# A change to a kernel

A Trainium2 kernel in raw Bass. Each change is traced through the code before it is run; then its result is given, and at the end why.

## The inputs

From the reference program:

~~~python
kernel_name = 'mk_macaron_d1_jaxref_r8_60652c'
_drawn_inputs = setup_inputs
def setup_inputs(seed: int=0):
    np.random.seed(seed)
    _w = jnp.asarray
    def _L0_attn_setup():
        import jax, jax.numpy as jnp
        import numpy as np
        B, S, D = (4, 256, 128)
        key = jax.random.key(seed)
        k1, k2, k3, k4 = jax.random.split(key, 4)
        x = jax.random.normal(k1, (B, S, D), dtype=jnp.float32)
        Qw = jax.random.normal(k2, (D, D), dtype=jnp.float32) / 40
        Kw = jax.random.normal(k3, (D, D), dtype=jnp.float32) / 40
        Vw = jax.random.normal(k4, (D, D), dtype=jnp.float32) / 40
        return {'x': x, 'Qw': Qw, 'Kw': Kw, 'Vw': Vw}
    _L0_attn_in = _L0_attn_setup()
    def _L0_ffn_setup():
        import jax, jax.numpy as jnp
        import numpy as np
        B, S, D, H, E = (2, 256, 128, 512, 8)
        key = jax.random.key(seed)
        k0, k1, k2, k3 = jax.random.split(key, 4)
        x = jax.random.normal(k0, (B, S, D), dtype=jnp.float32)
        router_w = jax.random.normal(k1, (E, D), dtype=jnp.float32) * 0.02
        w1 = jax.random.normal(k2, (E, D, H), dtype=jnp.float32) * 0.02
        w2 = jax.random.normal(k3, (E, H, D), dtype=jnp.float32) * 0.02
        return {'x': x, 'router_w': router_w, 'w1': w1, 'w2': w2}
    _L0_ffn_in = _L0_ffn_setup()
    _d = {'L0_attn_x': _L0_attn_in['x'], 'L0_attn_Qw': _L0_attn_in['Qw'], 'L0_attn_Kw': _L0_attn_in['Kw'], 'L0_attn_Vw': _L0_attn_in['Vw'], 'L0_ffn_router_w': _L0_ffn_in['router_w'], 'L0_ffn_w1': _L0_ffn_in['w1'], 'L0_ffn_w2': _L0_ffn_in['w2']}
    _x0 = _d['L0_attn_x']
    _d['L0_attn_x'] = jax.random.normal(jax.random.fold_in(jax.random.key(seed), 1), (4, 512, 128), dtype=_x0.dtype)
    del _x0
    return _d
def setup_inputs(seed=0):
    import zlib
    import numpy as np
    out = dict(_drawn_inputs(seed))
    spreads = {}
    factors = {'L0_attn_Qw': 8.0, 'L0_attn_Kw': 8.0}
    for name, (base, spread) in spreads.items():
        noise = np.random.default_rng([zlib.crc32(name.encode()), seed]).standard_normal(out[name].shape)
        drawn = base * np.exp(spread * noise) if base else spread * noise
        out[name] = jnp.asarray(drawn.astype(out[name].dtype))
    for name, factor in factors.items():
        out[name] = (out[name] * factor).astype(out[name].dtype)
    return out
~~~

## The kernel

This version passes the check below.

~~~python
from contextlib import ExitStack
from itertools import chain
import concourse.bass as bass
from concourse import mybir
F32 = mybir.dt.float32
BF16 = mybir.dt.bfloat16
I32 = mybir.dt.int32
ALU = mybir.AluOpType
ACT = mybir.ActivationFunctionType
AX = mybir.AxisListType.X
P = 128
D = 128
H = 512
E = 8
TOP = 2
BATCH, SEQ = 4, 512
TILES = BATCH * SEQ // P
GROUPS = 2
GT = TILES // GROUPS
HALF = GT // 2
HC = H // P
MAX_BLOCKS = (GT * P * TOP + (P - 1) * E) // P
LAG = 3
UNROLL = 4
HEAD = LAG + UNROLL + (MAX_BLOCKS - LAG - UNROLL) % UNROLL
MIDDLE = LAG + (MAX_BLOCKS - LAG) % UNROLL
LONG_HEAD = HEAD + 2 * UNROLL
BLOCKS = GROUPS * MAX_BLOCKS
LN_EPS = 1e-5
TOPK_EPS = 1e-9
SCORE_SCALE = float(D) ** -0.5
MASKED = -3.0e38
RSQRT_MAGIC = float(0x5F3759DF)
NEWTON_STEPS = 3
def macaron(nc, x, q_w, k_w, v_w, router_w, w1, w2, out):
    with ExitStack() as ctx:
        def sb(name, shape, dt=F32):
            return ctx.enter_context(nc.sbuf_tensor(name, shape, dt))
        def sem(name):
            return ctx.enter_context(nc.semaphore(name))
        slots_in = [nc.dram_tensor(f"slots_in{g}", (MAX_BLOCKS * P, D), F32).ap() for g in range(GROUPS)]
        slots_out = [nc.dram_tensor(f"slots_out{g}", (MAX_BLOCKS * P, D), F32).ap() for g in range(GROUPS)]
        ROWS = TOP * GT * P
        final_rows = nc.dram_tensor("final_rows", (ROWS + MAX_BLOCKS * P, D), F32).ap()
        numbered_slots = nc.dram_tensor("numbered_slots", (MAX_BLOCKS * P, D + 1), F32).ap()
        w1_sb, w2_sb = sb("w1_sb", [P, E * H]), sb("w2_sb", [P, E * H])
        qw, kw, vw = sb("qw", [P, D]), sb("kw", [P, D]), sb("vw", [P, D])
        router_rows, router_T = sb("router_rows", [E, D]), sb("router_T", [P, E])
        ident, ident16 = sb("ident", [P, P]), sb("ident16", [P, P], BF16)
        before16 = sb("before16", [P, P], BF16)
        ones16 = sb("ones16", [P, P], BF16)
        causal16 = sb("causal16", [P, P], BF16)
        rev_e = sb("rev_e", [P, E])
        block_floor = sb("block_floor", [P, E, GT])
        block_no = sb("block_no", [1, MAX_BLOCKS, E - 1])
        zeros = sb("zeros", [P, MAX_BLOCKS * D])
        numbered = sb("numbered", [P, MAX_BLOCKS, D + 1])
        xs = sb("xs", [P, TILES, D])
        xn_numbered = [sb(f"xn_numbered{k}", [P, GT, D + 1]) for k in range(TOP)]
        xn = [sb("xn0", [P, GT, D]), xn_numbered[0][:, :, 0:D]]
        stats = [sb(f"stats{g}", [P, GT, 6]) for g in range(GROUPS)]
        moments = sb("moments", [P, TILES, 2])
        var_eps, rstd, newton = sb("var_eps", [P, TILES]), sb("rstd", [P, TILES]), sb("newton", [P, TILES])
        half_bits = sb("half_bits", [P, TILES], I32)
        nT = [sb(f"nT{g}", [P, 2, HALF * P]) for g in range(GROUPS)]
        logit, shifted, expd = sb("logit", [P, GT, E]), sb("shifted", [P, GT, E]), sb("expd", [P, GT, E])
        key, logit2, work = sb("key", [P, GT, E]), sb("logit2", [P, GT, E]), sb("work", [P, GT, E])
        pick1, pick2 = sb("pick1", [P, GT, E]), sb("pick2", [P, GT, E])
        picked16 = sb("picked16", [P, GT, E], BF16)
        top, best = sb("top", [P, GT]), sb("best", [P, GT])
        prob1, prob2, den = sb("prob1", [P, GT]), sb("prob2", [P, GT]), sb("den", [P, GT])
        gate = [sb(f"gate{g}", [P, TOP, GT]) for g in range(GROUPS)]
        over = sb("over", [P, E, GT])
        n_blocks, last_block, first_block = sb("n_blocks", [P, E]), sb("last_block", [P, E]), sb("first_block", [P, E])
        slot = sb("slot", [P, GT, E])
        slot_f = sb("slot_f", [P, TOP, GT])
        slot_of = [sb(f"slot_of{g}", [P, TOP, GT], I32) for g in range(GROUPS)]
        past = sb("past", [1, MAX_BLOCKS, E - 1])
        expert_f = sb("expert_f", [1, MAX_BLOCKS])
        expert_at = sb("expert_at", [1, BLOCKS], I32)
        xb_numbered = [sb(f"xb_numbered{k}", [P, D + 1]) for k in range(UNROLL)]
        xb = [a[:, 0:D] for a in xb_numbered]
        row_of = sb("row_of", [P, MAX_BLOCKS], I32)
        xT = [sb(f"xT{k}", [P, P]) for k in range(UNROLL)]
        w1_block = [sb(f"w1_block{k}", [P, H]) for k in range(2)]
        act = [sb(f"act{k}", [P, H]) for k in range(2)]
        yb = [sb(f"yb{k}", [P, D]) for k in range(UNROLL)]
        y_rows = [sb(f"y_rows{g}", [P, GT, TOP, D]) for g in range(GROUPS)]
        QT, KT = [sb(f"QT{h}", [P, SEQ]) for h in range(2)], [sb(f"KT{h}", [P, SEQ]) for h in range(2)]
        V = [sb(f"V{h}", [P, HALF, D]) for h in range(2)]
        probs = [[sb(f"probs{h}{k}", [P, SEQ]) for k in range(2)] for h in range(2)]
        probs_T = [sb(f"probs_T{h}", [P, SEQ]) for h in range(2)]
        neg_max, exp_bias = sb("neg_max", [P, TILES]), sb("exp_bias", [P, TILES])
        row_sum, row_inv = sb("row_sum", [P, TILES]), sb("row_inv", [P, TILES])
        bank = [ctx.enter_context(nc.psum_tensor(f"bank{k}", [P, 512], F32)) for k in range(8)]
        xT_ps, h_ps, y_ps = bank[0:2], bank[2:4], bank[4:6]
        router_ps, route_ps = bank[6], bank[7]
        logit_ps, rank_ps = route_ps[:, 0:GT * E], route_ps[:, GT * E:2 * GT * E]
        count_ps = route_ps[:, 2 * GT * E:2 * GT * E + E]
        q_ps, k_ps, v_ps = [bank[2], bank[5]], [bank[3], bank[6]], bank[4]
        s_ps, pT_ps, o_ps = [bank[2:4], bank[5:7]], [bank[4], bank[7]], bank[0:2]
        x_in = [[sem(f"x_in{g}{h}") for h in range(2)] for g in range(GROUPS)]
        router_in, attn_w_in, w1_in, w2_in = sem("router_in"), sem("attn_w_in"), sem("w1_in"), sem("w2_in")
        consts, zeros_set = sem("consts"), sem("zeros_set")
        slots_zeroed = [sem(f"slots_zeroed{g}") for g in range(GROUPS)]
        router_T_ps, router_T_sb = sem("router_T_ps"), sem("router_T_sb")
        dve_step = sem("dve_step")
        normed, nT_written, nT_copied = sem("normed"), sem("nT_written"), sem("nT_copied")
        logits_ready = sem("logits_ready")
        shifted_ready, expd_ready = sem("shifted_ready"), sem("expd_ready")
        picked_ready, ranked = sem("picked_ready"), sem("ranked")
        slotted, routed = sem("slotted"), sem("routed")
        numbered_set, slots_numbered = sem("numbered_set"), sem("slots_numbered")
        second_copied, row_known = sem("second_copied"), sem("row_known")
        final_stored = [sem(f"final_stored{k}") for k in range(UNROLL)]
        final_loaded = [sem(f"final_loaded{q}") for q in range(GT // 2)]
        scattered = [sem(f"scattered{g}") for g in range(GROUPS)]
        gathered = [[sem(f"gathered{g}_{t}") for t in range(GT)] for g in range(GROUPS)]
        x_loaded = [sem(f"x_loaded{k}") for k in range(UNROLL)]
        y_stored = [sem(f"y_stored{k}") for k in range(UNROLL)]
        xT_ready, xT_copied = sem("xT_ready"), sem("xT_copied")
        w1_copied = sem("w1_copied")
        h_ready, act_ready = sem("h_ready"), sem("act_ready")
        y_ready, y_copied = sem("y_ready"), sem("y_copied")
        def pair(name):
            return [sem(f"{name}{h}") for h in range(2)]
        q_written, k_written, v_written = pair("q_written"), pair("k_written"), pair("v_written")
        q_copied, k_copied, v_copied = pair("q_copied"), pair("k_copied"), pair("v_copied")
        scored, bias_ready, exped = pair("scored"), pair("bias_ready"), pair("exped")
        pT_written, pT_copied = pair("pT_written"), pair("pT_copied")
        o_written, attended = pair("o_written"), pair("attended")
        counted = sem("counted")
        combined, out_stored = sem("combined"), sem("out_stored")
        block = ctx.enter_context(nc.Block())
        NORM_OF_ROUTE = [0, 1, 3, 5]
        NORM_OF_ATTEND = [2, 4]
        def nT_ps(n, h):
            return bank[6] if n == NORM_OF_ROUTE[3] else bank[h]
        def group_of_norm(n):
            return NORM_OF_ROUTE.index(n) % GROUPS if n in NORM_OF_ROUTE else NORM_OF_ATTEND.index(n)
        TRANSPOSES_BESIDE = 1
        LOGITS_BESIDE = 4
        RANKS_BESIDE = 7
        FIRST_RANKS_BESIDE = 1
        FIRST_COMBINE = MAX_BLOCKS + LAG + UNROLL
        FINAL_PACE = 5
        LAST_GROUP = 2 * BLOCKS - MAX_BLOCKS
        ALONE = 0
        def nth(c, i):
            return c + UNROLL * i
        def uses(c, i):
            return c // UNROLL + 1 + i
        def run_steps(eng, m, step, table=None, head=HEAD, middle=MIDDLE, beside=None, at_switch=None):
            base = m * BLOCKS
            def steps(first, n, i):
                more = []
                if table:
                    regs, lag = table
                    b0, b1 = max(first - lag, 0), min(first + n - lag, BLOCKS)
                    offsets = regs[:max(b1 - b0, 0)]
                    if offsets:
                        eng.load(offsets, expert_at[0:1, bass.ds(b0 + UNROLL * i, b1 - b0)])
                    more = [{b: eng.snap(reg, min_val=0, max_val=(E - 1) * H)
                             for b, reg in zip(range(b0, b1), offsets)}]
                for s in range(first, first + n):
                    last = s - BLOCKS if first >= BLOCKS else -1
                    step([L for L in range(LAG + 1) if last < L <= s], base + s, s, i, *more)
                    if beside and i is ALONE:
                        beside(s)
            def alone(first, end):
                for s in range(first, end, UNROLL):
                    steps(s, min(UNROLL, end - s), ALONE)
            def loop(first, end):
                if first < end:
                    with eng.Fori(0, (end - first) // UNROLL) as i:
                        steps(first, UNROLL, i)
            alone(0, head)
            loop(head, MAX_BLOCKS)
            if at_switch:
                at_switch()
            alone(MAX_BLOCKS, MAX_BLOCKS + middle)
            loop(MAX_BLOCKS + middle, BLOCKS)
            alone(BLOCKS, BLOCKS + LAG)
        @block.sync
        def _(sp):
            x_tiles = x.rearrange("b (t p) d -> p (b t) d", p=P)
            for g in range(GROUPS):
                for h in range(2):
                    t0 = g * GT + h * HALF
                    sp.dma_start(xs[:, t0:t0 + HALF, :], x_tiles[:, t0:t0 + HALF, :]).then_inc(x_in[g][h], 16)
                if g == 0:
                    sp.dma_start(router_rows[:], router_w).then_inc(router_in, 16)
            for e in range(0, E, 2):
                sp.dma_start(w1_sb[:, e * H:(e + 2) * H].rearrange("d (e h) -> d e h", h=H),
                             w1[e:e + 2].rearrange("e d h -> d e h")).then_inc(w1_in, 16)
            for e in range(0, E, 2):
                sp.dma_start(w2_sb[:, e * H:(e + 2) * H].rearrange("p (e c d) -> p e c d", c=HC, d=D),
                             w2[e:e + 2].rearrange("e (c p) d -> p e c d", p=P)).then_inc(w2_in, 16)
            for dst, src in ((qw, q_w), (kw, k_w), (vw, v_w)):
                sp.dma_start(dst[:], src).then_inc(attn_w_in, 16)
            def load(g, b, c, i):
                k = c % UNROLL
                last = c >= LAST_GROUP
                if c >= LAST_GROUP + UNROLL:
                    sp.wait_ge(row_known, c - LAST_GROUP + UNROLL * i - UNROLL + 1)
                elif c >= UNROLL:
                    sp.wait_ge(xT_ready, nth(c, i) - UNROLL + 1)
                here, source = (xb_numbered[k], numbered_slots) if last else (xb[k], slots_in[g])
                sp.dma_start(here[:], source[bass.ds(b * P, P), :]).then_inc(x_loaded[k], 16)
            def store(g, b, c, i):
                k = c % UNROLL
                sp.wait_ge(y_copied, nth(c, i) + 1)
                sp.dma_start(slots_out[g][bass.ds(b * P, P), :], yb[k][:]).then_inc(y_stored[k], 16)
            def expert_phase(m):
                base = m * BLOCKS
                def step(s, i):
                    for b, move in ((s + UNROLL, load), (s - LAG, store)):
                        if move is store and m == 1 and b >= MAX_BLOCKS:
                            continue
                        if 0 <= b < BLOCKS:
                            g = b // MAX_BLOCKS
                            move(g, b - g * MAX_BLOCKS + UNROLL * i, base + b, i)
                def steps(first, end):
                    for s in range(first, end):
                        step(s, ALONE)
                def loop(first, end):
                    with sp.Fori(0, (end - first) // UNROLL) as i:
                        for j in range(UNROLL):
                            step(first + j, i)
                sp.wait_ge(scattered[0], 16 * TOP * GT * (m + 1))
                for b in range(UNROLL):
                    load(0, b, base + b, ALONE)
                steps(0, HEAD)
                loop(HEAD, MAX_BLOCKS - UNROLL)
                sp.wait_ge(scattered[1], 16 * TOP * GT * (m + 1))
                steps(MAX_BLOCKS - UNROLL, MAX_BLOCKS + MIDDLE)
                loop(MAX_BLOCKS + MIDDLE, BLOCKS - UNROLL)
                steps(BLOCKS - UNROLL, BLOCKS + LAG)
            expert_phase(0)
            expert_phase(1)
            o_tiles = out.rearrange("b (t p) d -> p (b t) d", p=P)
            def store_out(t):
                sp.wait_ge(combined, TILES + t + 2)
                sp.dma_start(o_tiles[:, t:t + 2, :], xs[:, t:t + 2, :]).then_inc(out_stored, 16)
            for t in range(0, GT, 2):
                store_out(t)
            for k in range(UNROLL):
                stored = len([b for b in range(MAX_BLOCKS) if b % UNROLL == k])
                sp.wait_ge(final_stored[k], 16 * stored)
            final_tiles = final_rows[0:ROWS, :].rearrange("(p n) d -> p (n d)", p=P)
            for q in range(GT // 2):
                t = slice(2 * q, 2 * q + 2)
                part = slice(2 * q * TOP * D, 2 * (q + 1) * TOP * D)
                sp.dma_start(y_rows[1][:, t].rearrange("p t k d -> p (t k d)"),
                             final_tiles[:, part]).then_inc(final_loaded[q], 16)
            for t in range(GT, TILES, 2):
                store_out(t)
            sp.wait_ge(out_stored, 16 * TILES // 2)
        @block.gpsimd
        def _(pool):
            pool.memset(zeros[:], 0.0).then_inc(zeros_set, 1)
            pool.memset(ident[:], 0.0).then_inc(consts, 1)
            pool.memset(ident16[:], 0.0).then_inc(consts, 1)
            pool.memset(before16[:], 1.0).then_inc(consts, 1)
            pool.memset(ones16[:], 1.0).then_inc(consts, 1)
            pool.memset(causal16[:], 0.0).then_inc(consts, 1)
            pool.wait_ge(consts, 5)
            for m in (ident, ident16):
                pool.affine_select(out=m[:], in_=m[:], compare_op=ALU.not_equal, fill=1.0, base=0,
                                   pattern=[[-1, P]], channel_multiplier=1).then_inc(consts, 1)
            pool.affine_select(out=before16[:], in_=before16[:], compare_op=ALU.is_gt, fill=0.0, base=0,
                               pattern=[[1, P]], channel_multiplier=-1).then_inc(consts, 1)
            pool.affine_select(out=causal16[:], in_=causal16[:], compare_op=ALU.is_ge, fill=MASKED, base=0,
                               pattern=[[-1, P]], channel_multiplier=1).then_inc(consts, 1)
            pool.iota(rev_e[:], [[-1, E]], base=E, channel_multiplier=0,
                      allow_small_or_imprecise_dtypes=True).then_inc(consts, 1)
            pool.iota(block_floor[:], [[0, E], [P, GT]], base=0, channel_multiplier=0,
                      allow_small_or_imprecise_dtypes=True).then_inc(consts, 1)
            pool.iota(block_no[:], [[1, MAX_BLOCKS], [0, E - 1]], base=0, channel_multiplier=0,
                      allow_small_or_imprecise_dtypes=True).then_inc(consts, 1)
            for k in range(TOP):
                pool.iota(xn_numbered[k][:, :, D], [[TOP, GT]], base=k, channel_multiplier=TOP * GT,
                          allow_small_or_imprecise_dtypes=True).then_inc(consts, 1)
            pool.wait_ge(zeros_set, 1)
            for g in range(GROUPS):
                pool.dma_start(slots_in[g].rearrange("(p n) d -> p (n d)", p=P), zeros[:]).then_inc(slots_zeroed[g], 16)
            pool.memset(numbered[:], 0.0).then_inc(numbered_set, 1)
            pool.wait_ge(numbered_set, 1)
            pool.iota(numbered[:, :, D], [[1, MAX_BLOCKS]], base=ROWS, channel_multiplier=MAX_BLOCKS,
                      allow_small_or_imprecise_dtypes=True).then_inc(numbered_set, 1)
            def scatter(r):
                g = r % GROUPS
                if r < GROUPS:
                    pool.wait_ge(slots_zeroed[g], 16)
                pool.wait_ge(slotted, r + 1)
                for t in range(GT):
                    for k in range(TOP):
                        here, rows = slots_in[g], xn[g][:, t, :]
                        if r == 3:
                            here, rows = numbered_slots, xn_numbered[k][:, t, :]
                        pool.indirect_dma_start(
                            here, bass.IndirectOffsetOnAxis(ap=slot_of[g][:, k, t:t + 1], axis=0),
                            rows, None).then_inc(scattered[g], 16)
            def gather(p):
                g = p % GROUPS
                for k in range(UNROLL):
                    done = len([G for G in range((p + 1) * MAX_BLOCKS) if G % UNROLL == k])
                    pool.wait_ge(y_stored[k], 16 * done)
                for t in range(GT):
                    for k in range(TOP):
                        pool.indirect_dma_start(
                            y_rows[g][:, t, k, :], None, slots_out[g],
                            bass.IndirectOffsetOnAxis(ap=slot_of[g][:, k, t:t + 1], axis=0)
                        ).then_inc(gathered[g][t], 16)
                        yield
            def store_final(b):
                G = BLOCKS + MAX_BLOCKS + b
                pool.wait_ge(row_known, b + 1)
                pool.wait_ge(y_copied, G + 1)
                pool.indirect_dma_start(
                    final_rows, bass.IndirectOffsetOnAxis(ap=row_of[:, b:b + 1], axis=0),
                    yb[G % UNROLL][:], None).then_inc(final_stored[b % UNROLL], 16)
            scatter(0)
            scatter(1)
            pool.wait_ge(numbered_set, 2)
            pool.dma_start(numbered_slots.rearrange("(p n) d -> p n d", p=P), numbered[:]).then_inc(slots_numbered, 16)
            for p in range(GROUPS):
                for _ in gather(p):
                    pass
            scatter(2)
            pool.wait_ge(slots_numbered, 16)
            pool.wait_ge(second_copied, GT // 2)
            scatter(3)
            returning = gather(2)
            assert len([b for b in range(MAX_BLOCKS) if b % FINAL_PACE]) >= TOP * GT
            for b in range(MAX_BLOCKS):
                store_final(b)
                if b % FINAL_PACE:
                    next(returning, None)
        @block.scalar
        def _(sc):
            def copy_nT(n, h):
                g, idx = group_of_norm(n), 2 * n + h
                sc.wait_ge(nT_written, idx + 1)
                nc.scalar.copy(nT[g][:, h, :], nT_ps(n, h)[:]).then_inc(nT_copied, 1)
            def exp_logits(r):
                sc.wait_ge(shifted_ready, r + 1)
                nc.scalar.activation(expd[:], shifted[:], ACT.Exp).then_inc(expd_ready, 1)
            offset_regs = [sc.alloc_register(f"offset_act{n}") for n in range(UNROLL)]
            def expert_step(stages, c, s, i, offset):
                if 1 in stages:
                    G, k = nth(c - 1, i), (c - 1) % 2
                    if c - 1 >= 2:
                        sc.wait_ge(h_ready, G - 1)
                    nc.scalar.copy(w1_block[k][:], w1_sb[:, bass.ds(offset[s - 1], H)]).then_inc(w1_copied, 1)
                if 2 in stages:
                    G, k = nth(c - 2, i), (c - 2) % 2
                    sc.wait_ge(h_ready, G + 1)
                    if c - 2 >= 2:
                        sc.wait_ge(y_ready, G - 1)
                    nc.scalar.activation(act[k][:], h_ps[k][:], ACT.Gelu).then_inc(act_ready, 1)
            def expert_phase(m, **beside):
                sc.wait_ge(routed, GROUPS * m + 1)
                run_steps(sc, m, expert_step, table=(offset_regs, 1),
                          at_switch=lambda: sc.wait_ge(routed, GROUPS * (m + 1)), **beside)
            def project(a):
                for h in range(2):
                    sc.wait_ge(q_written[h], a + 1)
                    nc.scalar.copy(QT[h][:], q_ps[h][:]).then_inc(q_copied[h], 1)
                    sc.wait_ge(v_written[h], a + 1)
                    nc.scalar.copy(V[h][:].rearrange("p t d -> p (t d)"), v_ps[:]).then_inc(v_copied[h], 1)
            def attend(a):
                def soften(i, h):
                    n, t, w = HALF * a + i, GT * a + HALF * h + i, (i + 1) * P
                    sc.wait_ge(bias_ready[h], n + 1)
                    if n >= 2:
                        sc.wait_ge(pT_written[h], n - 1)
                    nc.scalar.activation(probs[h][n % 2][:, 0:w], s_ps[h][n % 2][:, 0:w], ACT.Exp,
                                         bias=exp_bias[:, t:t + 1], scale=SCORE_SCALE,
                                         accum_out=row_sum[:, t:t + 1]).then_inc(exped[h], 1)
                def copy_pT(i, h):
                    n, w = HALF * a + i, (i + 1) * P
                    sc.wait_ge(pT_written[h], n + 1)
                    if n:
                        sc.wait_ge(o_written[h], n)
                    nc.scalar.copy(probs_T[h][:, 0:w], pT_ps[h][:, 0:w]).then_inc(pT_copied[h], 1)
                units = [(i, h) for i in range(HALF) for h in range(2)]
                soften(*units[0])
                soften(*units[1])
                for u in range(GT):
                    if u + 2 < GT:
                        soften(*units[u + 2])
                    copy_pT(*units[u])
            def copy_both(n):
                copy_nT(n, 0)
                copy_nT(n, 1)
            sc.wait_ge(router_T_ps, 1)
            nc.scalar.copy(router_T[:], router_ps[:, 0:E]).then_inc(router_T_sb, 1)
            copy_both(NORM_OF_ROUTE[0])
            exp_logits(0)
            copy_both(NORM_OF_ROUTE[1])
            exp_logits(1)
            sc.wait_ge(w1_in, 16 * E // 2)
            expert_phase(0)
            copy_both(NORM_OF_ATTEND[0])
            project(0)
            attend(0)
            copy_both(NORM_OF_ROUTE[2])
            exp_logits(2)
            copy_both(NORM_OF_ATTEND[1])
            project(1)
            attend(1)
            def route_last(s):
                if s == TRANSPOSES_BESIDE:
                    copy_nT(NORM_OF_ROUTE[3], 0)
                if s == TRANSPOSES_BESIDE + 1:
                    copy_nT(NORM_OF_ROUTE[3], 1)
                q = s - TRANSPOSES_BESIDE - 2
                if 0 <= q < GT // 2:
                    pair_of_tiles = slice(2 * q, 2 * q + 2)
                    nc.scalar.copy(xn_numbered[1][:, pair_of_tiles, 0:D],
                                   xn[1][:, pair_of_tiles, :]).then_inc(second_copied, 1)
            expert_phase(1, head=LONG_HEAD, beside=route_last)
            exp_logits(3)
        @block.vector
        def _(dve):
            v = nc.vector
            steps = [0]
            counts = [0]
            unaggregated = []
            def then(ins):
                ins.then_inc(dve_step, 1)
                steps[0] += 1
                dve.wait_ge(dve_step, steps[0])
                return ins
            def aggregate():
                if unaggregated:
                    t, count = unaggregated.pop()
                    dve.wait_ge(counted, count)
                    return v.bn_aggr(moments[:, t, :], stats[t // GT][:, t % GT, :])
            def tile_stats(t):
                v.bn_stats(stats[t // GT][:, t % GT, :], xs[:, t, :]).then_inc(counted, 1)
                counts[0] += 1
                aggregate()
                unaggregated.append((t, counts[0]))
            ln_work = var_eps, half_bits, rstd, newton
            def normalise(*norms):
                tiles = [(n, t) for n in norms for t in range(GT)]
                then(aggregate())
                first = GT * group_of_norm(norms[0])
                var_eps, half_bits, rstd, newton = (a[:, first:first + len(tiles)] for a in ln_work)
                then(v.tensor_scalar(var_eps, moments[:, first:first + len(tiles), 1], LN_EPS, None, ALU.add))
                then(v.tensor_scalar(half_bits, var_eps.bitcast(I32), 1, None, ALU.logical_shift_right))
                then(v.tensor_scalar(rstd.bitcast(I32), half_bits, -1.0, RSQRT_MAGIC, ALU.mult, ALU.add))
                yield
                for k in range(NEWTON_STEPS):
                    if k == 2:
                        yield
                    then(v.tensor_tensor(newton, rstd, rstd, ALU.mult))
                    then(v.scalar_tensor_tensor(newton, newton, -0.5, var_eps, ALU.mult, ALU.mult))
                    then(v.scalar_tensor_tensor(rstd, newton, 1.5, rstd, ALU.add, ALU.mult))
                for j, (n, t) in enumerate(tiles):
                    if j and j % HALF == 0:
                        yield
                    g = group_of_norm(n)
                    v.tensor_scalar(xn[g][:, t, :], xs[:, g * GT + t, :], moments[:, g * GT + t, 0:1], rstd[:, j:j + 1],
                                    ALU.subtract, ALU.mult).then_inc(normed, 1)
                dve.wait_ge(normed, (norms[-1] + 1) * GT)
                yield
            def per_tile(a):
                return a[:].unsqueeze(2).to_broadcast([P, GT, E])
            def pick_top(scores, chosen):
                then(v.tensor_tensor(key[:], scores[:], per_tile(top), ALU.is_equal))
                then(v.tensor_tensor(key[:], key[:], rev_e[:].unsqueeze(1).to_broadcast([P, GT, E]), ALU.mult))
                then(v.tensor_reduce(best[:], key[:], AX, ALU.max))
                then(v.tensor_tensor(chosen[:], key[:], per_tile(best), ALU.is_equal))
            def route(r):
                g = r % GROUPS
                dve.wait_ge(logits_ready, r + 1)
                then(v.tensor_copy(logit[:], logit_ps.rearrange("p (t e) -> p t e", e=E)))
                then(v.tensor_reduce(top[:], logit[:], AX, ALU.max))
                v.tensor_tensor(shifted[:], logit[:], per_tile(top), ALU.subtract).then_inc(shifted_ready, 1)
                yield
                pick_top(logit, pick1)
                dve.wait_ge(shifted_ready, r + 1)
                yield
                then(v.scalar_tensor_tensor(logit2[:], pick1[:], MASKED, logit[:], ALU.mult, ALU.add))
                then(v.tensor_reduce(top[:], logit2[:], AX, ALU.max))
                pick_top(logit2, pick2)
                v.tensor_tensor(picked16[:], pick1[:], pick2[:], ALU.add).then_inc(picked_ready, 1)
                yield
                dve.wait_ge(ranked, r + 1)
                then(v.tensor_tensor(over[:], count_ps.unsqueeze(2).to_broadcast([P, E, GT]),
                                     block_floor[:], ALU.is_gt))
                then(v.tensor_reduce(n_blocks[:], over[:], AX, ALU.add))
                then(v.tensor_tensor_scan(last_block[:], n_blocks[:], n_blocks[:], 0.0, ALU.add, ALU.bypass))
                then(v.tensor_tensor(first_block[:], last_block[:], n_blocks[:], ALU.subtract))
                then(v.scalar_tensor_tensor(
                    slot[:], first_block[:].unsqueeze(1).to_broadcast([P, GT, E]), float(P),
                    rank_ps.rearrange("p (t e) -> p t e", e=E), ALU.mult, ALU.add))
                yield
                for k, chosen in enumerate((pick1, pick2)):
                    then(v.tensor_tensor(work[:], slot[:], chosen[:], ALU.mult))
                    then(v.tensor_reduce(slot_f[:, k, :], work[:], AX, ALU.add))
                v.tensor_copy(slot_of[g][:], slot_f[:]).then_inc(slotted, 1)
                yield
                then(v.tensor_tensor(past[:], block_no[:],
                                     last_block[0:1, 0:E - 1].unsqueeze(1).to_broadcast([1, MAX_BLOCKS, E - 1]),
                                     ALU.is_ge))
                then(v.tensor_reduce(expert_f[:], past[:], AX, ALU.add))
                v.tensor_scalar(expert_at[:, g * MAX_BLOCKS:(g + 1) * MAX_BLOCKS], expert_f[:], float(H), None,
                                ALU.mult).then_inc(routed, 1)
                dve.wait_ge(routed, r + 1)
                yield
            def gates(r):
                g = r % GROUPS
                dve.wait_ge(expd_ready, r + 1)
                then(v.tensor_reduce(den[:], expd[:], AX, ALU.add))
                then(v.reciprocal(prob1[:], den[:]))
                then(v.tensor_tensor(work[:], expd[:], pick2[:], ALU.mult))
                then(v.tensor_reduce(prob2[:], work[:], AX, ALU.add))
                yield
                then(v.tensor_tensor(prob2[:], prob2[:], prob1[:], ALU.mult))
                then(v.scalar_tensor_tensor(den[:], prob1[:], TOPK_EPS, prob2[:], ALU.add, ALU.add))
                then(v.reciprocal(den[:], den[:]))
                then(v.scalar_tensor_tensor(gate[g][:, 0, :], prob1[:], 0.5, den[:], ALU.mult, ALU.mult))
                then(v.scalar_tensor_tensor(gate[g][:, 1, :], prob2[:], 0.5, den[:], ALU.mult, ALU.mult))
                yield
            def rest(pieces):
                for _ in pieces:
                    pass
            def expert_step(stages, c, s, i):
                m = (c - s) // BLOCKS
                if 0 in stages:
                    G, k = nth(c, i), c % UNROLL
                    dve.wait_ge(xT_ready, G + 1)
                    if c >= UNROLL:
                        dve.wait_ge(h_ready, G - UNROLL + 1)
                    v.tensor_copy(xT[k][:], xT_ps[c % 2][:, 0:P]).then_inc(xT_copied, 1)
                    b = s - MAX_BLOCKS
                    if m == 1 and b >= 0:
                        v.tensor_copy(row_of[:, b:b + 1], xb_numbered[k][:, D:D + 1]).then_inc(row_known, 1)
                if 3 in stages:
                    c3 = c - 3
                    G, k = nth(c3, i), c3 % UNROLL
                    dve.wait_ge(y_ready, G + 1)
                    b = s - LAG - MAX_BLOCKS
                    if m == 1 and b >= UNROLL:
                        dve.wait_ge(final_stored[b % UNROLL], 16 * (b // UNROLL + i))
                    elif c3 >= UNROLL:
                        dve.wait_ge(y_stored[k], 16 * (uses(c3, i) - 1))
                    v.tensor_copy(yb[k][:], y_ps[c3 % 2][:, 0:D]).then_inc(y_copied, 1)
            def combine(p, tiles):
                g = p % GROUPS
                for k in range(TOP):
                    for n, t in enumerate(tiles):
                        tile = xs[:, g * GT + t, :]
                        if k:
                            dve.wait_ge(dve_step, steps[0] - len(tiles) + n + 1)
                        elif p == 3:
                            dve.wait_ge(final_loaded[t // 2], 16)
                        else:
                            dve.wait_ge(gathered[g][t], 16 * TOP * (p // GROUPS + 1))
                        add = v.scalar_tensor_tensor(tile, y_rows[g][:, t, k, :], gate[g][:, k, t:t + 1], tile,
                                                     ALU.mult, ALU.add)
                        add.then_inc(combined if k else dve_step, 1)
                    if not k:
                        steps[0] += len(tiles)
            def combine_and_count(p, tiles):
                combine(p, tiles)
                for t in tiles:
                    dve.wait_ge(combined, p * GT + t + 1)
                    tile_stats(p * GT + t)
            def pair_of(q):
                return range(2 * q, 2 * q + 2)
            def copy_keys(a):
                for h in range(2):
                    dve.wait_ge(k_written[h], a + 1)
                    v.tensor_copy(KT[h][:], k_ps[h][:]).then_inc(k_copied[h], 1)
            def attend(a, beside):
                def maxima(i, h):
                    n, t, w = HALF * a + i, GT * a + HALF * h + i, (i + 1) * P
                    dve.wait_ge(scored[h], n + 1)
                    then(v.reduce_max(neg_max[:, t:t + 1], s_ps[h][n % 2][:, 0:w], AX, negate=True))
                    v.tensor_scalar(exp_bias[:, t:t + 1], neg_max[:, t:t + 1], SCORE_SCALE, None,
                                    ALU.mult).then_inc(bias_ready[h], 1)
                def finish(i, h):
                    n, t = HALF * a + i, GT * a + HALF * h + i
                    dve.wait_ge(exped[h], n + 1)
                    then(v.reciprocal(row_inv[:, t:t + 1], row_sum[:, t:t + 1]))
                    dve.wait_ge(o_written[h], n + 1)
                    v.scalar_tensor_tensor(xs[:, t, :], o_ps[h][:, 0:D], row_inv[:, t:t + 1],
                                           xs[:, t, :], ALU.mult, ALU.add).then_inc(attended[h], 1)
                    beside(2 * i + h)
                    dve.wait_ge(attended[h], n + 1)
                    tile_stats(t)
                units = [(i, h) for i in range(HALF) for h in range(2)]
                for u in range(3):
                    maxima(*units[u])
                for u in range(GT):
                    if u + 3 < GT:
                        maxima(*units[u + 3])
                    finish(*units[u])
            dve.wait_ge(consts, 14)
            for t in range(GT):
                if t % HALF == 0:
                    dve.wait_ge(x_in[0][t // HALF], 16)
                tile_stats(t)
            rest(normalise(NORM_OF_ROUTE[0]))
            rest(route(0))
            rest(gates(0))
            for t in range(GT):
                if t % HALF == 0:
                    dve.wait_ge(x_in[1][t // HALF], 16)
                tile_stats(GT + t)
            rest(normalise(NORM_OF_ROUTE[1]))
            pieces = chain(route(1), gates(1))
            next(pieces)
            next(pieces)
            def beside_first(s):
                q, odd = divmod(s - FIRST_COMBINE, 2)
                if s < MAX_BLOCKS:
                    next(pieces, None)
                elif s == MAX_BLOCKS:
                    rest(pieces)
                    dve.wait_ge(scattered[0], 16 * TOP * GT)
                elif q >= GT // 2:
                    next(norm_pieces, None)
                elif q >= 0 and odd:
                    combine_and_count(0, pair_of(q))
            norm_pieces = normalise(NORM_OF_ATTEND[0])
            run_steps(dve, 0, expert_step, head=LONG_HEAD, middle=MAX_BLOCKS, beside=beside_first)
            rest(norm_pieces)
            copy_keys(0)
            attend(0, lambda u: combine_and_count(1, pair_of(u // 2 - 1)) if u in (2, 4, 6) else None)
            combine_and_count(1, pair_of(3))
            dve.wait_ge(scattered[1], 16 * TOP * GT)
            rest(normalise(NORM_OF_ROUTE[2], NORM_OF_ATTEND[1]))
            rest(route(2))
            copy_keys(1)
            attend(1, lambda u: None)
            pieces = chain(normalise(NORM_OF_ROUTE[3]), gates(2), iter([None]), route(3))
            for _ in range(3):
                next(pieces)
            def beside_last(s):
                q, r = divmod(s - (MAX_BLOCKS + LAG - 2) - 2 * FINAL_PACE, FINAL_PACE)
                if s < MAX_BLOCKS:
                    next(pieces, None)
                elif 0 <= q < GT // 2 and r == 0:
                    combine(2, pair_of(q))
                    combined_pairs.append(q)
            combined_pairs = []
            run_steps(dve, 1, expert_step, head=LONG_HEAD, middle=MAX_BLOCKS, beside=beside_last)
            rest(gates(3))
            combine(2, range(2 * len(combined_pairs), GT))
            for q in range(GT // 2):
                combine(3, pair_of(q))
        @block.tensor
        def _(pe):
            offset_regs = [pe.alloc_register(f"offset_pe{n}") for n in range(UNROLL)]
            def transpose_normed(n, h):
                g, idx = group_of_norm(n), 2 * n + h
                if idx >= 2:
                    pe.wait_ge(nT_copied, idx - 1)
                if n == NORM_OF_ROUTE[3] and h:
                    pe.wait_ge(nT_copied, idx)
                for t in range(HALF):
                    pe.wait_ge(normed, n * GT + h * HALF + t + 1)
                    mm = nc.tensor.transpose(nT_ps(n, h)[:, t * P:(t + 1) * P], xn[g][:, h * HALF + t, :], ident[:])
                mm.then_inc(nT_written, 1)
            def transpose_both(n):
                transpose_normed(n, 0)
                transpose_normed(n, 1)
            def logits(r):
                g, n = r % GROUPS, NORM_OF_ROUTE[r]
                if r:
                    pe.wait_ge(routed, r)
                for h in range(2):
                    pe.wait_ge(nT_copied, 2 * n + h + 1)
                    for t in range(HALF):
                        c = (h * HALF + t) * E
                        mm = nc.tensor.matmul(logit_ps[:, c:c + E], nT[g][:, h, t * P:(t + 1) * P], router_T[:],
                                              start=True, stop=True)
                mm.then_inc(logits_ready, 1)
            def ranks(r):
                pe.wait_ge(picked_ready, r + 1)
                flat = picked16[:].rearrange("p t e -> p (t e)")
                nc.tensor.matmul(rank_ps, before16[:], flat, start=True, stop=True, skip_group_check=True)
                for k in range(1, GT):
                    nc.tensor.matmul(rank_ps[:, k * E:GT * E], ones16[:], flat[:, 0:(GT - k) * E],
                                     start=False, stop=True, skip_group_check=True)
                for t in range(GT):
                    mm = nc.tensor.matmul(count_ps, ones16[:], picked16[:, t, :], start=(t == 0), stop=(t == GT - 1))
                mm.then_inc(ranked, 1)
            def expert_phase(m, **beside):
                def step(stages, c, s, i, offset):
                    if 0 in stages:
                        G, k = nth(c, i), c % 2
                        pe.wait_ge(x_loaded[c % UNROLL], 16 * uses(c, i))
                        if c >= 2:
                            pe.wait_ge(xT_copied, G - 1)
                        nc.tensor.transpose(xT_ps[k][:, 0:P], xb[c % UNROLL][:], ident[:]).then_inc(xT_ready, 1)
                    if 2 in stages:
                        c2 = c - 2
                        G, k = nth(c2, i), c2 % 2
                        pe.wait_ge(xT_copied, G + 1)
                        pe.wait_ge(w1_copied, G + 1)
                        if c2 >= 2:
                            pe.wait_ge(act_ready, G - 1)
                        for q in range(HC):
                            mm = nc.tensor.matmul(h_ps[k][:, q * P:(q + 1) * P], w1_block[k][:, q * P:(q + 1) * P],
                                                  xT[c2 % UNROLL][:], start=True, stop=True)
                        mm.then_inc(h_ready, 1)
                    if 3 in stages:
                        c3 = c - 3
                        G, k = nth(c3, i), c3 % 2
                        at = offset[s - 3]
                        pe.wait_ge(act_ready, G + 1)
                        if c3 >= 2:
                            pe.wait_ge(y_copied, G - 1)
                        for q in range(HC):
                            mm = nc.tensor.matmul(y_ps[k][:, 0:D], act[k][:, q * P:(q + 1) * P],
                                                  w2_sb[:, bass.ds(at + q * D, D)], start=(q == 0), stop=(q == HC - 1))
                        mm.then_inc(y_ready, 1)
                pe.wait_ge(routed, GROUPS * m + 1)
                run_steps(pe, m, step, table=(offset_regs, LAG),
                          at_switch=lambda: pe.wait_ge(routed, GROUPS * (m + 1)), **beside)
            def project(a, h, between=lambda: None):
                pe.wait_ge(nT_copied, 2 * NORM_OF_ATTEND[a] + h + 1)
                x_T = nT[a][:, h, :]
                nc.tensor.matmul(q_ps[h][:], qw[:], x_T, start=True, stop=True).then_inc(q_written[h], 1)
                nc.tensor.matmul(k_ps[h][:], kw[:], x_T, start=True, stop=True).then_inc(k_written[h], 1)
                between()
                if h:
                    pe.wait_ge(v_copied[0], a + 1)
                for t in range(HALF):
                    mm = nc.tensor.matmul(v_ps[:, t * D:(t + 1) * D], x_T[:, t * P:(t + 1) * P], vw[:],
                                          start=True, stop=True)
                mm.then_inc(v_written[h], 1)
            def attend(a):
                def score(i, h):
                    n, w = HALF * a + i, (i + 1) * P
                    if i >= 2:
                        pe.wait_ge(exped[h], n - 1)
                    bank_s = s_ps[h][n % 2]
                    nc.tensor.matmul(bank_s[:, 0:w], QT[h][:, i * P:w], KT[h][:, 0:w], start=True, stop=True,
                                     skip_group_check=True)
                    nc.tensor.matmul(bank_s[:, i * P:w], ident16[:], causal16[:], start=False, stop=True,
                                     skip_group_check=True).then_inc(scored[h], 1)
                def transpose_probs(i, h):
                    n = HALF * a + i
                    pe.wait_ge(exped[h], n + 1)
                    if i:
                        pe.wait_ge(pT_copied[h], n)
                    for j in range(i + 1):
                        mm = nc.tensor.transpose(pT_ps[h][:, j * P:(j + 1) * P],
                                                 probs[h][n % 2][:, j * P:(j + 1) * P], ident[:])
                    mm.then_inc(pT_written[h], 1)
                def mix(i, h):
                    n = HALF * a + i
                    pe.wait_ge(pT_copied[h], n + 1)
                    if i:
                        pe.wait_ge(attended[h], n)
                    for j in range(i + 1):
                        mm = nc.tensor.matmul(o_ps[h][:, 0:D], probs_T[h][:, j * P:(j + 1) * P], V[h][:, j, :],
                                              start=(j == 0), stop=(j == i))
                    mm.then_inc(o_written[h], 1)
                for h in range(2):
                    pe.wait_ge(q_copied[h], a + 1)
                    pe.wait_ge(k_copied[h], a + 1)
                pe.wait_ge(v_copied[1], a + 1)
                units = [(i, h) for i in range(HALF) for h in range(2)]
                for u in range(3):
                    score(*units[u])
                transpose_probs(*units[0])
                for u in range(GT):
                    if u + 3 < GT:
                        score(*units[u + 3])
                    if u + 1 < GT:
                        transpose_probs(*units[u + 1])
                    mix(*units[u])
            pe.wait_ge(consts, 14)
            pe.wait_ge(router_in, 16)
            nc.tensor.transpose(router_ps[:, 0:E], router_rows[:], ident[0:E, 0:E]).then_inc(router_T_ps, 1)
            pe.wait_ge(router_T_sb, 1)
            transpose_both(NORM_OF_ROUTE[0])
            logits(0)
            ranks(0)
            transpose_both(NORM_OF_ROUTE[1])
            logits(1)
            pe.wait_ge(w2_in, 16 * E // 2)
            expert_phase(0, beside=lambda s: ranks(1) if s == FIRST_RANKS_BESIDE else None)
            pe.wait_ge(y_copied, BLOCKS)
            pe.wait_ge(attn_w_in, 48)
            transpose_both(NORM_OF_ATTEND[0])
            project(0, 0)
            project(0, 1)
            attend(0)
            for h in range(2):
                pe.wait_ge(attended[h], HALF)
            transpose_both(NORM_OF_ROUTE[2])
            logits(2)
            transpose_both(NORM_OF_ATTEND[1])
            project(1, 0, between=lambda: ranks(2))
            project(1, 1)
            pe.wait_ge(routed, 3)
            attend(1)
            for h in range(2):
                pe.wait_ge(attended[h], 2 * HALF)
            def route_last(s):
                if s == TRANSPOSES_BESIDE:
                    transpose_normed(NORM_OF_ROUTE[3], 0)
                if s == TRANSPOSES_BESIDE + 1:
                    transpose_normed(NORM_OF_ROUTE[3], 1)
                if s == LOGITS_BESIDE:
                    logits(3)
                if s == RANKS_BESIDE:
                    ranks(3)
            expert_phase(1, head=LONG_HEAD, beside=route_last)
_INS = ['L0_attn_x', 'L0_attn_Qw', 'L0_attn_Kw', 'L0_attn_Vw', 'L0_ffn_router_w', 'L0_ffn_w1', 'L0_ffn_w2']
def kernel(**inputs):
    import numpy as _np
    import concourse.bacc as _bacc
    from concourse import mybir as _mybir
    from concourse.bass_utils import run_bass_kernel_spmd as _run
    nc = _bacc.Bacc("TRN2", target_bir_lowering=False, num_devices=1)
    arrays, args = {}, []
    for name in _INS:
        a = _np.ascontiguousarray(inputs[name])
        arrays[f"in_{name}"] = a
        args.append(nc.dram_tensor(f"in_{name}", a.shape, _mybir.dt.from_np(a.dtype), kind="ExternalInput").ap())
    out = nc.dram_tensor("out", inputs['L0_attn_x'].shape, _mybir.dt.float32, kind="ExternalOutput").ap()
    macaron(nc, *args, out)
    r = _run(nc, [arrays], core_ids=[0])
    return r.results[0]["out"]
~~~

## The check

Each version is built for the chip and then run in the instruction-level simulator with its race detector on. The run must end, and the outputs must be finite and agree with the reference within bounds. A version can fail by a data race, a semaphore race, a deadlock, NaN or inf, wrong values, a read of memory that it has not written, or a refusal by the build. The simulator fills memory that was never written with NaN and refuses most reads of bytes that still belong to an earlier tile.

## Change 1, to the kernel above

~~~diff
--- before.py
+++ after.py
@@ -22,6 +22,7 @@
 MAX_BLOCKS = (GT * P * TOP + (P - 1) * E) // P
 LAG = 3
 UNROLL = 4
+PACE_BLOCKS, PACE_TRANSFERS = 4, 3
 HEAD = LAG + UNROLL + (MAX_BLOCKS - LAG - UNROLL) % UNROLL
 MIDDLE = LAG + (MAX_BLOCKS - LAG) % UNROLL
 LONG_HEAD = HEAD + 2 * UNROLL
@@ -288,26 +289,32 @@
             pool.wait_ge(numbered_set, 1)
             pool.iota(numbered[:, :, D], [[1, MAX_BLOCKS]], base=ROWS, channel_multiplier=MAX_BLOCKS,
                       allow_small_or_imprecise_dtypes=True).then_inc(numbered_set, 1)
-            def scatter(r):
+            def pace(first_block, n):
+                pool.wait_ge(y_copied, first_block + 1 + (n * PACE_BLOCKS) // PACE_TRANSFERS)
+            def scatter(r, beside=None):
                 g = r % GROUPS
                 if r < GROUPS:
                     pool.wait_ge(slots_zeroed[g], 16)
                 pool.wait_ge(slotted, r + 1)
                 for t in range(GT):
                     for k in range(TOP):
+                        if beside is not None:
+                            pace(beside, TOP * t + k)
                         here, rows = slots_in[g], xn[g][:, t, :]
                         if r == 3:
                             here, rows = numbered_slots, xn_numbered[k][:, t, :]
                         pool.indirect_dma_start(
                             here, bass.IndirectOffsetOnAxis(ap=slot_of[g][:, k, t:t + 1], axis=0),
                             rows, None).then_inc(scattered[g], 16)
-            def gather(p):
+            def gather(p, beside=None):
                 g = p % GROUPS
                 for k in range(UNROLL):
                     done = len([G for G in range((p + 1) * MAX_BLOCKS) if G % UNROLL == k])
                     pool.wait_ge(y_stored[k], 16 * done)
                 for t in range(GT):
                     for k in range(TOP):
+                        if beside is not None:
+                            pace(beside, TOP * t + k)
                         pool.indirect_dma_start(
                             y_rows[g][:, t, k, :], None, slots_out[g],
                             bass.IndirectOffsetOnAxis(ap=slot_of[g][:, k, t:t + 1], axis=0)
@@ -321,16 +328,17 @@
                     final_rows, bass.IndirectOffsetOnAxis(ap=row_of[:, b:b + 1], axis=0),
                     yb[G % UNROLL][:], None).then_inc(final_stored[b % UNROLL], 16)
             scatter(0)
-            scatter(1)
+            scatter(1, beside=0)
             pool.wait_ge(numbered_set, 2)
             pool.dma_start(numbered_slots.rearrange("(p n) d -> p n d", p=P), numbered[:]).then_inc(slots_numbered, 16)
-            for p in range(GROUPS):
-                for _ in gather(p):
-                    pass
+            for _ in gather(0, beside=MAX_BLOCKS):
+                pass
+            for _ in gather(1):
+                pass
             scatter(2)
             pool.wait_ge(slots_numbered, 16)
             pool.wait_ge(second_copied, GT // 2)
-            scatter(3)
+            scatter(3, beside=BLOCKS)
             returning = gather(2)
             assert len([b for b in range(MAX_BLOCKS) if b % FINAL_PACE]) >= TOP * GT
             for b in range(MAX_BLOCKS):
~~~

### Trace

1. The diff, in order.
 - Constants: `PACE_BLOCKS, PACE_TRANSFERS = 4, 3`.
 - New `pace(first_block, n)`: a wait on the gpsimd queue for `y_copied` at `first_block + 1 + (4n)//3`.
 - `scatter(r, beside=None)`: with `beside`, one such wait ahead of each of its 16 indirect DMAs; n = 2t + k runs 0..15.
 - `gather(p, beside=None)`: the same wait ahead of each of its 16 gathers.
 - Call sites: `scatter(1, beside=0)`, `gather(0, beside=MAX_BLOCKS)`, `gather(1)` unpaced, `scatter(3, beside=BLOCKS)`.
 No buffer, bank, shape or increment changes.

2. Numbers. GT = 8 and TOP = 2, so MAX_BLOCKS = (2048 + 1016)//128 = 3064//128 = 23 and BLOCKS = 46. HEAD = 7 + 16 % 4 = 7, MIDDLE = 3 + 20 % 4 = 3, LONG_HEAD = 15. The steps (4n)//3 for n = 0..15 are 0, 1, 2, 4, 5, 6, 8, 9, 10, 12, 13, 14, 16, 17, 18, 20. `y_copied` is raised by one per block, only by stage 3 of the vector engine's `expert_step`; it ends at 46 after phase 0 and 92 after phase 1.

3. Scoping and legality. `pace` reads `y_copied`, created at the top, and is defined before its callers. The name `first_block` inside `pace` is a parameter that hides the SBUF tensor only within that function, which never uses the tensor. A wait on a semaphore is legal on this queue and changes nothing in memory. That is clean.

4. `scatter(1, beside=0)`, first transfer. The gpsimd queue waits `slotted` >= 2, then `y_copied` >= 1. Does `slotted` reach 2 early enough? The vector engine runs two pieces of `route(1)`, then more through `beside_first` in its head of 15 steps. PE runs `ranks(1)` after its step 1, and no scatter of group 1 is needed for that. Block 0 comes from `slots_in0`, filled by the unpaced `scatter(0)`. Step 3 of the vector engine copies block 0, so `y_copied` >= 1 is met.

5. Middle transfer, n = 7: threshold 10, so block 9 must be copied. Its copy waits `y_stored[1]` for 16 * (uses(9) - 1) = 32, the stores of blocks 1 and 5. The sync queue issues the store of block 5 at s = 8, inside `loop(HEAD, MAX_BLOCKS - UNROLL)`. That wait is met.

6. Last transfer, n = 15: threshold 0 + 1 + 20 = 21, so block 20 must be copied. n = 14 needs only 19. Who waits for all sixteen transfers? The sync queue: `sp.wait_ge(scattered[1], 16 * TOP * GT * (m + 1))`, which is 256, all sixteen completions. It stands after `loop(7, 19)`. That loop makes 3 trips over s = 7..18; at s = 18 it issues load 22 and store 15. So before the scatter completes, sync has issued loads 0..22 and stores 0..15 and nothing further.

7. Can the vector engine raise `y_copied` to 21 with only those? Block 20 is copied at s = 23. Within that step, stage 0 comes first, for block 23: `dve.wait_ge(xT_ready, G + 1)` = 24. PE's transpose of block 23 waits `x_loaded[3]` for 16 * uses(23) = 96, six loads: blocks 3, 7, 11, 15, 19, 23. Load 23 is issued by sync at s = 19, behind the wait on `scattered[1]`. So stage 0 of step 23 never passes while the scatter is unfinished.

8. A second route to the same block. Stage 3 for block 20 waits `y_stored[0]` >= 16 * (6 - 1) = 80, the stores of blocks 0, 4, 8, 12 and 16. Store 16 also sits at s = 19 in sync, behind the same wait. Step 22 of the vector engine copies block 19, which needs store 15, already issued. So `y_copied` stops at 20.

9. The cycle: gpsimd holds scatter 15 until `y_copied` >= 21; the vector engine waits for `xT_ready` 24; PE waits for the load of block 23; sync waits for `scattered[1]` 256, now at most 240; that needs scatter 15. No other instruction raises any of these semaphores. The trip counts are static and no timing enters, so the cycle holds on every schedule. Before the change `scatter(1)` waited only for slots and zeroing, which kept this edge absent.

10. `gather(0, beside=23)`, had that point been reached. The thresholds are 24 + (4n)//3, at most 44, within 46. But the vector engine consumes these gathers between its own steps: FIRST_COMBINE = 23 + 3 + 4 = 30, and `beside_first` combines pair q at s = 31 + 2q. At s = 31 block 28 is copied, so `y_copied` = 29; tiles 0 and 1 need n up to 3, threshold 28, which is met.
 At s = 33 block 30 is copied, so `y_copied` = 31. Pair 1 waits on `gathered[0][3]`, whose transfers n = 6 and 7 need 32 and 33. The vector engine alone raises `y_copied`, and it is blocked in that combine. This is a second, independent deadlock.

11. `scatter(3, beside=46)`: last threshold 46 + 21 = 67, block 66. Sync in phase 1 stops before load 69 on `scattered[1]` >= 512; the vector engine's step for block 66 first wants `xT_ready` 70. It is the same cycle as step 9, shifted by 46.

12. Data order. The added waits remove none of the old ones: `slots_zeroed`, `slotted`, `y_stored`, `numbered_set` and `slots_numbered` all remain, and the order of DMAs on the queue is unchanged. Is any slot buffer rewritten earlier than before? Every paced transfer only moves later, and its consumers still wait on `scattered` or `gathered`. No new race appears.

13. Weighing. The cycle over scatter 15 of round 1 is met first and is certain; the gather cycle and the phase 1 cycle lie behind it. The forecast is that the run stops in phase 0 with 20 blocks copied and never ends.

Verdict before the run: it deadlocks (chance of passing: 2 in 100).

### Result

The version deadlocked.

~~~text
DeadlockException: Deadlock detected!
simulate(): machine quiescent with 5 timeline(s) still parked — deadlock:
  Core 0: PE waits for SP, SP waits for PL, PL waits for DVE, DVE waits for PE.
  The program has branches, so an instruction said to be still to come may never run.
  Core 0: PE is stuck at I-3867 (EventSemaphore, just before kernel.py:710): x_loaded3 (Sem158) is 80 and must be >= 96. SP I-192 (DMACopy, kernel.py:210) would add 16, but comes 1 instruction after I-191, where SP is stuck; 9 more instructions would add to it.
  Core 0: SP is stuck at I-191 (EventSemaphore, just before kernel.py:210): scattered1 (Sem138) is 240 and must be >= 256. PL I-722 (DMACopy, kernel.py:306) would add 16, but comes 1 instruction after I-721, where PL is stuck; 16 more instructions would add to it.
  Core 0: PL is stuck at I-721 (RegisterMove, just before kernel.py:306): y_copied (Sem169) is 20 and must be >= 21. DVE I-2277 (TensorCopy, kernel.py:560) would add 1, but comes 3 instructions after I-2273, where DVE is stuck; 67 more instructions would add to it.
  Core 0: DVE is stuck at I-2273 (EventSemaphore, just before kernel.py:547): xT_ready (Sem163) is 23 and must be >= 24. PE I-3868 (Matmult, kernel.py:710) would add 1, but comes 1 instruction after I-3867, where PE is stuck; 32 more instructions would add to it.
  Core 0: ACT is stuck at I-1292 (EventSemaphore, just before kernel.py:369): h_ready (Sem166) is 21 and must be >= 22. PE I-3875 (Matmult, kernel.py:719) would add 1, but comes 6 instructions after I-3867, where PE is stuck; 34 more instructions would add to it.
~~~

## Trying a fix

Step 9 found this cycle: `y_copied` is 20 and needs 21, `scattered1` 240 of 256, `x_loaded3` 80 of 96, `xT_ready` 23 of 24. Steps 10 and 11 name the same slip. One slower rate, within the combine's two blocks per four transfers, mends all three.

~~~diff
--- before.py
+++ after.py
@@ -23,5 +23,5 @@
 LAG = 3
 UNROLL = 4
-PACE_BLOCKS, PACE_TRANSFERS = 4, 3
+PACE_BLOCKS, PACE_TRANSFERS = 1, 2
 HEAD = LAG + UNROLL + (MAX_BLOCKS - LAG - UNROLL) % UNROLL
 MIDDLE = LAG + (MAX_BLOCKS - LAG) % UNROLL
~~~

The scatters now end at thresholds 8 and 54, under the 20 and 66 copies reachable before sync needs them. For pair q the last gather needs 24 + (4q + 3)//2 = 25 + 2q, while the combine begins with 29 + 2q copied. Every paced wait stays. The remaining risk is a fault in the untested second half of the run; the old data waits remain, so it weighs little. Chance of passing: 94 in 100.

The patched version passed the check.

The run confirms that the counts at all three paced places can be met in the simulator; the patched version was not run on a chip. The patch cures the fault and keeps every paced wait. It gives up spread: a scatter's thresholds now cover 8 blocks instead of 21. In `scatter(3, beside=BLOCKS)` the thresholds up to 52 are met once `slotted` reaches 4, so the first twelve waits can hold little back.

## Why change 1 failed

A transfer must not wait for progress that the transfer's own consumer gates. The rule comes from the code: sync asks for all sixteen completions of a scatter, and the vector engine for the gathers of pairs 1 to 3, before the last blocks that those paces awaited can be copied. Before the change `scatter(1)` waited only for `slots_zeroed` and `slotted`, so no count of `y_copied` held it. The waits form a cycle with fixed counts, so a chip would hang too; no chip run is shown.

The trace in hindsight. The forecast was right. Steps 6 to 9 decided it, and the message bears out their counts. One sentence of step 9 is too broad: other instructions do raise these semaphores, as the message counts, but those still to come stand behind the stuck waits on the same queues.

The failing run settles only the first cycle; those of steps 10 and 11 lay behind it and were never reached. The patched version passes both places: for the last pair, q = 3, the gathers need 31 copies while 35 are made before the combine, and the last transfer of `scatter(3)` needs 54 with 66 reachable.

To carry over. When a transfer is paced by a progress semaphore, compare its last threshold with the highest count reachable while each queue that waits for that transfer's completion stands at that wait, including the pipeline's load lead and lag; where the engine that raises the count also consumes the transfer, compare each threshold with the count at that use.
